# A change to a kernel

A Trainium2 kernel in raw Bass. Each change is traced through the code before it is run; then its result is given, and at the end why.

## The inputs

From the reference program:

~~~python
kernel_name = 'mk_adj_resnorm_d2_adj_r2_1b96e1'
~~~

The reference program's inputs, by name, type and shape:

~~~text
x: float32 [16, 512, 256]
adj: float32 [16, 512, 512]
nodemask: bool [16, 512]
L0_gnn_W_qkv: float32 [256, 1536]
L0_gnn_W_out: float32 [512, 256]
L0_gnn_b_out: float32 [256]
L1_gnn_Wv: float32 [256, 256]
L1_gnn_bv: float32 [256]
L1_gnn_aw: float32 [512, 1]
L1_gnn_ab: float32 [1]
L1_gnn_Wk: float32 [3, 256, 256]
L1_gnn_bk: float32 [3, 256]
~~~

## The kernel

This version passes the check below. Parts that the changes do not touch are left out, as marked.

~~~python
from contextlib import ExitStack
import concourse.bass as bass
from concourse import mybir
P = 128
F32 = mybir.dt.float32
F32R = mybir.dt.float32r
BF16 = mybir.dt.bfloat16
U8 = mybir.dt.uint8
ALU = mybir.AluOpType
ACT = mybir.ActivationFunctionType
HEADS = 8
DH = 64
GAIN = 0.33
SCORE_SCALE = DH ** -0.5
SLOPE = 0.2
EPS_NORM = 1e-5
EPS_SUM = 1e-12
MASKED = 1e30
LOWEST = -3.0e38
LAYER0_JOBS = [
    (-1, "x_transpose", 0), (-1, "x_transpose", 1), (-1, "query", 0), (-1, "key", 0),
    (0, "value", 0), (1, "value", 1), (2, "value", 2), (3, "value", 3),
    (5, "query", 1), (6, "key", 1), (13, "query", 2), (14, "key", 2), (21, "query", 3), (22, "key", 3),
    (24, "mixed_value", 0), (26, "adj_transpose", 0), (27, "adj_transpose", 1), (28, "mixed_value", 1),
    (29, "adj_transpose", 2), (30, "adj_transpose", 3),
    (34, "adj_product", 0), (34, "adj_product", 1), (35, "adj_product", 2), (35, "adj_product", 3),
    (35, "out_product", 0), (35, "out_product", 1)]
LAYER1_JOBS = [
    (4, "x1_transpose", 0), (4, "x1_transpose", 1),
    (7, "hop0", 0), (7, "hop0", 1), (8, "hop0", 2), (8, "hop0", 3), (9, "source_score", 0),
    (10, "hop12", 0), (11, "hop12", 1), (15, "hop12", 2), (16, "hop12", 3),
    (17, "diffuse2", 0), (18, "diffuse2", 1), (19, "diffuse2", 2), (20, "diffuse2", 3),
    (23, "diffuse1", 0), (23, "diffuse1", 1), (25, "diffuse1", 2), (25, "diffuse1", 3)]
LAYER0_SIDE = [(28, "edge_split", 0), (28, "edge_split", 1), (31, "edge_split", 2), (32, "edge_split", 3),
               (30, "head_split", 0), (30, "head_split", 1), (33, "head_split", 2), (35, "head_split", 3)]
LAYER1_SIDE = [(0, "moments0", 0), (1, "normalize0", 0),
               (9, "edge_score", 0), (9, "edge_score", 1), (10, "alpha_exp", 0), (10, "alpha_exp", 1),
               (11, "alpha_split", 0), (11, "alpha_split", 1), (11, "edge_score", 2), (11, "edge_score", 3),
               (12, "alpha_exp", 2), (12, "alpha_exp", 3), (13, "alpha_split", 2), (13, "alpha_split", 3),
               (21, "hop1_split", 0), (21, "hop1_split", 1), (27, "moments1", 0), (28, "normalize1", 0)]
SPLITS = ("x_transpose", "query", "key", "value", "mixed_value", "x1_transpose", "hop12",
          "edge_split", "head_split", "alpha_split", "hop1_split")
RING = 3
SLOTS = range(-1, 36)
class Plan:
    def __init__(self, layer0, layer1, offset):
        jobs = (LAYER0_JOBS if layer0 else []) + (LAYER1_JOBS if layer1 else [])
        side = (LAYER0_SIDE if layer0 else []) + (LAYER1_SIDE if layer1 else [])
        self.jobs = sorted(jobs, key=lambda j: j[0])
        self.layer0, self.layer1 = layer0, layer1
        self.slots = {slot: [j[1:] for j in self.jobs if j[0] == slot] for slot in SLOTS}
        self.side = {slot: [j[1:] for j in side if j[0] == slot] for slot in SLOTS}
        self.order = {j[1:]: n for n, j in enumerate(self.jobs)}
        self.bank = {j[1:]: (n + offset) % RING for n, j in enumerate(self.jobs)}
        split = [j for slot in SLOTS for j in self.side[slot] + self.slots[slot] if j[0] in SPLITS]
        self.split = {j: n for n, j in enumerate(split)}
FULL = Plan(True, True, 0)
FIRST = Plan(True, False, (-len(LAYER0_JOBS)) % RING)
LAST = Plan(False, True, 0)
assert len(FULL.jobs) % RING == 0
class Signal:
    def __init__(self, sem, first, full):
        self.sem, self.first, self.full = sem, first, full
    def total(self, step, count, unit=1):
        if isinstance(step, int):
            return ((0 if step == 0 else self.first + (step - 1) * self.full) + count) * unit
        assert self.first + count > 0, "a wait on a register must be on a value above zero"
        return step * (self.full * unit) + (self.first - self.full + count) * unit
    def wait(self, eng, step, count, unit=1):
        value = self.total(step, count, unit)
        if not isinstance(value, int) or value > 0:
            eng.wait_ge(self.sem, value)
def graph_layers(nc, x, adj, nodemask, w_qkv, w_out, b_out, w_v, b_v, att_w, att_b, w_k, b_k, out):
    B, N, D = x.shape
    NT = N // P
    KT = D // P
    HD = HEADS * DH
    HT = HD // P
    PAIRS = HEADS // 2
    UNITS = HEADS * NT
    HOPS = w_k.shape[0]
    BUFS = 3
    assert NT == 4 and KT == 2 and HT == 4 and HOPS == 3 and N == 512
    ctx = ExitStack()
    with ctx:
        def sb(name, shape, dt=F32):
            return ctx.enter_context(nc.sbuf_tensor(name, shape, dt))
        def sem(name):
            return ctx.enter_context(nc.semaphore(name))
        def every(name, count):
            return Signal(sem(name), count, count)
        def layer1_only(name, count):
            return Signal(sem(name), 0, count)
        x_in = sb("x_in", [P, NT, D])
        adj_in = sb("adj_in", [P, NT, N])
        mask_in = sb("mask_in", [P, N], U8)
        mix = sb("mix", [P, NT, D])
        x_hi, x_lo = sb("x_hi", [P, KT, N], F32R), sb("x_lo", [P, KT, N], F32R)
        q_hi, q_lo = sb("q_hi", [P, 2, N], F32R), sb("q_lo", [P, 2, N], F32R)
        k_hi, k_lo = sb("k_hi", [P, 2, N], F32R), sb("k_lo", [P, 2, N], F32R)
        value = sb("value", [P, NT, HEADS, 2, DH], F32R)
        mixed_hi, mixed_lo = sb("mixed_hi", [P, NT, D], F32R), sb("mixed_lo", [P, NT, D], F32R)
        column_bias = sb("column_bias", [P, N], BF16)
# ... lines 104 to 110 left out
        probs = sb("probs", [P, BUFS, N])
        turned_hi, turned_lo = sb("turned_hi", [P, NT, N], F32R), sb("turned_lo", [P, NT, N], F32R)
        heads = sb("heads", [P, HT, N])
        adj_t = sb("adj_t", [P, NT, N])
        edge_hi, edge_lo = sb("edge_hi", [P, NT, N], F32R), sb("edge_lo", [P, NT, N], F32R)
# ... lines 116 to 142 left out
        def flat(t):
            return t[:, :, :].rearrange("p a b -> p (a b)")
# ... lines 145 to 166 left out
        bank = [ctx.enter_context(nc.psum_tensor(f"job_bank{i}", [P, 512], F32)) for i in range(RING)]
        score_bank = [ctx.enter_context(nc.psum_tensor(f"score_bank{i}", [P, 512], F32)) for i in range(2)]
        turned_bank = [ctx.enter_context(nc.psum_tensor(f"turned_bank{i}", [P, 512], F32)) for i in range(2)]
        out_bank = ctx.enter_context(nc.psum_tensor("out_bank", [P, 512], F32))
        def parts(name, index):
# ... lines 172 to 174 left out
            return {
# ... lines 176 to 183 left out
                "alpha_split": lambda: (edge_hi[:, index, :], edge_lo[:, index, :]),
                "head_split": lambda: tuple(t[:, index // 2, :] for t in heads_at),
            }[name]()
        def whole(plan, name, index):
            if name == "hop1_split":
                return hop1[:, 2 * index:2 * index + 2, :]
            if name in ("edge_split", "alpha_split"):
                return edge[:, index % 2, :]
            if name == "head_split":
                return heads[:, index, :]
            b = bank[plan.bank[name, index]]
            if name == "hop12":
                return b[:, D:2 * D]
            if name == "value":
                return b[:, :].rearrange("p (h d) -> p h d", h=HEADS)
            return b[:, :]
        x_loaded = every("x_loaded", 1)
        adj_loaded = every("adj_loaded", 1)
        mask_loaded = every("mask_loaded", 1)
        mask_read = every("mask_read", 1)
        row_masks_written = every("row_masks_written", 1)
        x_bias_written = every("x_bias_written", 1)
        job_done = Signal(sem("job_done"), len(FIRST.jobs), len(FULL.jobs))
        high_written = Signal(sem("high_written"), len(FIRST.split), len(FULL.split))
        split_written = Signal(sem("split_written"), len(FIRST.split), len(FULL.split))
        scores_done = every("scores_done", UNITS)
        max_written = every("max_written", UNITS)
        exp_bias_written = every("exp_bias_written", UNITS)
        exp_written = every("exp_written", UNITS)
        inv_written = every("inv_written", UNITS)
        probs_written = every("probs_written", UNITS)
        probs_turned = every("probs_turned", UNITS)
        turned_high = every("turned_high", UNITS)
        turned_split = every("turned_split", UNITS)
        head_done = every("head_done", HEADS)
        head_low_copied = every("head_low_copied", HEADS)
        head_written = every("head_written", HEADS)
        edge_exp_written = every("edge_exp_written", NT)
        edge_written = every("edge_written", NT)
        adj_part_written = every("adj_part_written", NT)
        mix_written = every("mix_written", 2)
        moments0 = layer1_only("moments0", 2 * NT + 1)
        rstd0_written = layer1_only("rstd0_written", 1)
        x1_written = layer1_only("x1_written", NT)
        hop0_written = layer1_only("hop0_written", NT)
        edge_score_written = layer1_only("edge_score_written", NT)
        leaky_written = layer1_only("leaky_written", NT)
        alpha_exp_written = layer1_only("alpha_exp_written", NT)
        alpha_written = layer1_only("alpha_written", NT)
        alpha_sum_written = layer1_only("alpha_sum_written", NT)
# ... lines 234 to 236 left out
        y_written = layer1_only("y_written", NT)
        moments1 = layer1_only("moments1", 2 * NT + 1)
        rstd1_written = layer1_only("rstd1_written", 1)
        out_written = layer1_only("out_written", 1)
        out_stored = every("out_stored", 1)
        wqkv_loaded = sem("wqkv_loaded")
        wk_loaded = sem("wk_loaded")
# ... lines 244 to 253 left out
        def f32(t):
            return t.bitcast(F32)
        def halves(b):
            return b[:, :].rearrange("p (a d) -> p a d", a=2)
        block = ctx.enter_context(nc.Block())
        @block.sync
        def _(sp):
# ... lines 261 to 279 left out
            def loaded_once():
                sp.wait_ge(wqkv_loaded, 16 * KT)
            def load_graph(s, plan):
# ... lines 283 to 297 left out
                if not isinstance(s, int) or s > 0:
                    job_done.wait(sp, s - 1, plan.order["adj_transpose", NT - 1] + 1)
                else:
                    sp.wait_ge(setup_dve, SETUP_DVE_STEPS)
                sp.dma_start(adj_in[:, :, :], adj[bass.ds(s, 1)].rearrange("b (t p) n -> p (b t) n", p=P)
                             ).then_inc(adj_loaded.sem, 16)
            def store_graph(s, g):
                loaded_once()
                out_written.wait(sp, s, 1)
                sp.dma_start(out[bass.ds(g, 1)].rearrange("b (t p) d -> p (b t) d", p=P), y[:, :, :]
                             ).then_inc(out_stored.sem, 16)
# ... lines 309 to 318 left out
        def _(pe):
            def split_product(dst, pairs, first=True):
                for n, (a_hi, a_lo, b_hi, b_lo) in enumerate(pairs):
                    nc.tensor.matmul(dst, a_hi, b_hi, start=(n == 0), stop=False)
                    nc.tensor.matmul(dst, a_hi, b_lo, start=False, stop=False)
                    last = nc.tensor.matmul(dst, a_lo, b_hi, start=False, stop=(n == len(pairs) - 1))
                return last
            pe.wait_ge(ident_written, 1)
            pe.wait_ge(setup_dve, MASK_ROWS_STEP)
            nc.tensor.transpose(bank[0][:, 0:B * NT], mask_rows, ident[0:B * NT, 0:B * NT]).then_inc(setup_pe, 1)
            pe.wait_ge(setup_act, 2)
            for t in range(HT):
                for c in range(KT):
# ... lines 332 to 334 left out
            last.then_inc(setup_pe, 1)
            pe.wait_ge(wv_loaded, 16)
            for t in range(KT):
                for c in range(KT):
                    last = nc.tensor.transpose(score_bank[0][:, t * D + c * P:t * D + (c + 1) * P],
                                               wv_raw[:, c, t * P:(t + 1) * P], ident[:, :])
            last.then_inc(setup_pe, 1)
            pe.wait_ge(setup_dve, PROJ_READY_STEP)
            for c in range(KT):
                for t in range(HT):
# ... lines 345 to 354 left out
            last.then_inc(setup_pe, 1)
            pe.wait_ge(setup_dve, SETUP_DVE_STEPS)
            def bank_read(plan, name, index):
                if name in SPLITS:
                    return split_written, plan.split[name, index] + 1
                return {"adj_transpose": edge_exp_written, "adj_product": adj_part_written,
                        "out_product": mix_written, "hop0": hop0_written, "source_score": edge_score_written,
                        "diffuse2": hop1_written, "diffuse1": hops_summed
                        }[name], NT if name == "source_score" else index + 1
            def begin(plan, s, name, index):
                n = plan.order[name, index] - RING
                if n >= 0:
                    signal, count = bank_read(plan, *plan.jobs[n][1:])
                    signal.wait(pe, s, count)
                elif not isinstance(s, int) or s > 0:
                    signal, count = bank_read(FULL, *LAYER0_JOBS[n][1:])
                    signal.wait(pe, s - 1, count)
                return bank[plan.bank[name, index]]
            def split_ready(plan, s, name, index):
                split_written.wait(pe, s, plan.split[name, index] + 1)
            def tile(index):
                return slice(index * P, (index + 1) * P)
            def job(plan, s, name, index):
                done = job_done.sem
                b = begin(plan, s, name, index)
                if name in ("x_transpose", "x1_transpose", "adj_transpose"):
                    if index == 0:
                        if name == "x_transpose":
                            x_loaded.wait(pe, s, 1, 16)
                        elif name == "adj_transpose":
                            adj_loaded.wait(pe, s, 1, 16)
                        else:
                            x1_written.wait(pe, s, NT)
                    src = {"x_transpose": x_in, "x1_transpose": x1, "adj_transpose": adj_in}[name]
                    for t in range(NT):
# ... lines 390 to 424 left out
                elif name == "source_score":
                    last = split_product(b[:, :], [(wsrc_hi[:, t, :], wsrc_lo[:, t, :], x1_hi[:, t, :], x1_lo[:, t, :])
                                                   for t in range(KT)])
                elif name == "hop12":
                    last = split_product(b[:, :], [(x1_hi[:, t, tile(index)], x1_lo[:, t, tile(index)],
                                                    w12_hi[:, t, :], w12_lo[:, t, :]) for t in range(KT)])
                elif name == "diffuse2":
                    if index == 0:
                        split_ready(plan, s, "hop12", NT - 1)
                        split_ready(plan, s, "alpha_split", NT - 1)
                    last = split_product(b[:, 0:D + 2], [(edge_hi[:, j, tile(index)], edge_lo[:, j, tile(index)],
                                                          hop_hi[:, j, :], hop_lo[:, j, :]) for j in range(NT)])
                elif name == "diffuse1":
                    if index == 0:
                        split_ready(plan, s, "hop1_split", 1)
                    last = split_product(b[:, 0:D], [(edge_hi[:, j, tile(index)], edge_lo[:, j, tile(index)],
                                                      hop_hi[:, j, 0:D], hop_lo[:, j, 0:D]) for j in range(NT)])
                last.then_inc(done, 1)
            def score(s, plan, u):
                h, i = divmod(u, NT)
                pair, rows = h // 2, slice((h % 2) * DH, (h % 2 + 1) * DH)
                if i == 0 and h % 2 == 0:
                    split_ready(plan, s, "key", pair)
                max_written.wait(pe, s, u - 1)
                split_product(score_bank[u % 2][:, :],
                              [(q_hi[rows, pair % 2, tile(i)], q_lo[rows, pair % 2, tile(i)],
                                k_hi[rows, pair % 2, :], k_lo[rows, pair % 2, :])]).then_inc(scores_done.sem, 1)
            def turn(s, u):
                probs_written.wait(pe, s, u + 1)
                turned_split.wait(pe, s, u - 1)
                for j in range(NT):
                    last = nc.tensor.transpose(turned_bank[u % 2][:, tile(j)], probs[:, u % BUFS, tile(j)], ident[:, :])
                last.then_inc(probs_turned.sem, 1)
            def weigh(s, plan, h):
                if h == 0:
                    split_ready(plan, s, "value", NT - 1)
                head_written.wait(pe, s, h)
                turned_split.wait(pe, s, NT * h + NT)
                for j in range(NT):
                    both = value[:, j, h, :, :].rearrange("p a d -> p (a d)")
                    nc.tensor.matmul(out_bank[:, :], both, turned_hi[:, j, :], start=(j == 0), stop=False)
                    last = nc.tensor.matmul(out_bank[:, :], both, turned_lo[:, j, :], start=False, stop=(j == NT - 1))
                last.then_inc(head_done.sem, 1)
            def step(s, plan):
                for slot in SLOTS:
                    if plan.layer0 and 0 <= slot < UNITS:
                        score(s, plan, slot)
                    for name, index in plan.slots[slot]:
                        job(plan, s, name, index)
                    if plan.layer0 and slot % NT == 2 and 0 <= slot // NT - 1 < HEADS:
                        weigh(s, plan, slot // NT - 1)
                    if plan.layer0 and 0 <= slot - 2 < UNITS:
                        turn(s, slot - 2)
            step(0, FIRST)
            with pe.Fori(1, B) as s:
                step(s, FULL)
            step(B, LAST)
        @block.scalar
        def _(act):
            for t in range(KT):
                act.wait_ge(wqkv_loaded, 16 * KT)
                cols = wqkv_raw[t].rearrange("p (h i d) -> p i h d", h=HEADS, i=3)
                nc.scalar.activation(wvh[:, t, :].rearrange("p (h d) -> p h d", h=HEADS), cols[:, 2], ACT.Copy
                                     ).then_inc(setup_act, 1)
            for t in range(KT):
                cols = wqkv_raw[t].rearrange("p (h i d) -> p i h d", h=HEADS, i=3)
                for i in range(3):
                    nc.scalar.activation(wqkv_hi[:, t, i, :].rearrange("p (h d) -> p h d", h=HEADS), cols[:, i],
                                         ACT.Copy).then_inc(setup_hi, 1)
            act.wait_ge(wk_loaded, 16 * KT)
            for t in range(KT):
                nc.scalar.activation(w12_hi[:, t, :].rearrange("p (k d) -> p k d", k=2), wk_raw[:, t, 1:3, :],
                                     ACT.Copy).then_inc(setup_hi, 1)
            for t in range(KT):
                act.wait_ge(setup_dve, ATT_PROJ_STEP)
                nc.scalar.activation(w0_hi[:, t, 0:D], wk_raw[:, t, 0, :], ACT.Copy).then_inc(setup_hi, 1)
                nc.scalar.activation(w0_hi[:, t, D:D + 2], att_proj[:, t, :], ACT.Copy).then_inc(setup_hi, 1)
                nc.scalar.activation(wsrc_hi[:, t, :], src_rep[:, t, :], ACT.Copy).then_inc(setup_hi, 1)
                nc.scalar.activation(wmix_hi[:, t, :], wmix_raw[:, t, :], ACT.Copy).then_inc(setup_hi, 1)
            for t in range(HT):
                nc.scalar.activation(wout_hi[:, t, :], wout[:, t, :], ACT.Copy).then_inc(setup_hi, 1)
            act.wait_ge(setup_dve, SETUP_DVE_STEPS)
            def split(plan, s, name, index):
                if name in plan_banks:
                    job_done.wait(act, s, plan.order[name, index] + 1)
                elif name == "edge_split":
                    edge_written.wait(act, s, index + 1)
                    if index == 0 and plan.layer1:
                        job_done.wait(act, s, plan.order["diffuse1", NT - 1] + 1)
                elif name == "alpha_split":
                    alpha_written.wait(act, s, index + 1)
                elif name == "hop1_split":
                    hop1_written.wait(act, s, 2 * index + 2)
                    job_done.wait(act, s, plan.order["diffuse2", NT - 1] + 1)
                elif name == "head_split":
                    head_written.wait(act, s, 2 * index + 2)
                    scores_done.wait(act, s, UNITS - 2 * NT if index < 2 else UNITS)
                if name == "mixed_value":
                    b = bank[plan.bank[name, index]]
# ... lines 524 to 533 left out
            plan_banks = {name for _, name, _ in LAYER0_JOBS + LAYER1_JOBS}
            def job(plan, s, name, index):
                if name in SPLITS:
                    split(plan, s, name, index)
                elif name == "adj_transpose":
                    b = bank[plan.bank[name, index]]
                    job_done.wait(act, s, plan.order[name, index] + 1)
                    nc.scalar.activation(adj_t[:, index, :], b[:, :], ACT.Copy)
                    if index >= 2:
                        split_written.wait(act, s, plan.split["edge_split", index - 2] + 1)
                    nc.scalar.activation(edge[:, index % 2, :], b[:, :], ACT.Exp, scale=-1.0
                                         ).then_inc(edge_exp_written.sem, 1)
                elif name == "edge_score":
                    job_done.wait(act, s, plan.order["source_score", 0] + 1)
                    hop0_written.wait(act, s, NT)
                    if index >= 2:
                        split_written.wait(act, s, plan.split["alpha_split", index - 2] + 1)
                    nc.scalar.activation(edge[:, index % 2, :], bank[plan.bank["source_score", 0]][:, :], ACT.Identity,
                                         bias=target_score[:, index:index + 1]).then_inc(edge_score_written.sem, 1)
                elif name == "alpha_exp":
                    leaky_written.wait(act, s, index + 1)
                    nc.scalar.activation(edge[:, index % 2, :], edge[:, index % 2, :], ACT.Exp
                                         ).then_inc(alpha_exp_written.sem, 1)
            def exponent(s, u):
                i, half = u % NT, probs[:, u % BUFS, :]
                exp_bias_written.wait(act, s, u + 1)
                nc.scalar.activation(half, half, ACT.Exp, bias=exp_bias[:, u % 2:u % 2 + 1],
                                     scale=row_scale[:, i:i + 1], accum_out=row_sum[:, i:i + 1]
                                     ).then_inc(exp_written.sem, 1)
            def turned(ap_of, u):
                return ap_of[:, :, (u % NT) * P:(u % NT + 1) * P]
            def split_turned(s, u):
                probs_turned.wait(act, s, u + 1)
                head_done.wait(act, s, u // NT)
                nc.scalar.activation(turned(turned_hi, u), turned_bank[u % 2][:, :].rearrange("p (j i) -> p j i", j=NT),
                                     ACT.Copy).then_inc(turned_high.sem, 1)
            def take_head(s, h):
                rows = slice((h % 2) * DH, (h % 2 + 1) * DH)
                head_done.wait(act, s, h + 1)
                nc.scalar.activation(heads[rows, h // 2, :], out_bank[DH:2 * DH, :], ACT.Copy
                                     ).then_inc(head_low_copied.sem, 1)
            def step(s, plan):
                for slot in SLOTS:
                    if plan.layer0 and 0 <= slot < UNITS:
                        exponent(s, slot)
                    if plan.layer0 and slot % NT == 3 and 0 <= slot // NT - 1 < HEADS:
                        take_head(s, slot // NT - 1)
                    for name, index in plan.side[slot] + plan.slots[slot]:
                        job(plan, s, name, index)
                    if plan.layer0 and 0 <= slot - 2 < UNITS:
                        split_turned(s, slot - 2)
            step(0, FIRST)
            with act.Fori(1, B) as s:
                step(s, FULL)
            step(B, LAST)
        @block.vector
        def _(dve):
            setup = [0]
            def link(instruction):
                setup[0] += 1
                instruction.then_inc(setup_dve, 1)
                dve.wait_ge(setup_dve, setup[0])
            dve.wait_ge(mask_rows_loaded, 16)
            link(nc.vector.tensor_copy(mask_rows, mask_rows_u8))
            assert setup[0] == MASK_ROWS_STEP
            dve.wait_ge(small_loaded, 16 * 5)
            for t in range(KT):
# ... lines 601 to 609 left out
            dve.wait_ge(setup_pe, 2)
            for t in range(HT):
                link(nc.vector.tensor_copy(wvh_t[:, t, :], bank[1 + t // 2][:, (t % 2) * D:(t % 2 + 1) * D]))
            dve.wait_ge(setup_pe, 3)
# ... lines 614 to 657 left out
            def masks(s):
                exp_written.wait(dve, s, 0)
                col = mask_col[:, bass.ds(s * NT, NT)]
                nc.vector.tensor_copy(row_mask[:, :], col)
                nc.vector.tensor_scalar(row_scale[:, :], col, SCORE_SCALE, None, ALU.mult)
                nc.vector.tensor_scalar(row_neg_scale[:, :], col, -SCORE_SCALE, None, ALU.mult
                                        ).then_inc(row_masks_written.sem, 1)
                mask_loaded.wait(dve, s, 1, 16)
                nc.vector.tensor_scalar(column_bias[:, :], mask_in[:, :], -1.0, MASKED, ALU.add, ALU.mult
                                        ).then_inc(mask_read.sem, 1)
                mask_read.wait(dve, s, 1)
                row_masks_written.wait(dve, s, 1)
            def score_max(s, u):
                i = u % NT
                scores_done.wait(dve, s, u + 1)
                probs_turned.wait(dve, s, u - 1 if u < 2 else u - 2)
                nc.vector.memset(wait_carrier[:, :], 0.0)
                nc.vector.tensor_tensor_reduce(
                    out=probs[:, u % BUFS, :], in0=score_bank[u % 2][:, :], in1=column_bias[:, :], scale=1.0,
                    scalar=LOWEST, op0=ALU.add, op1=ALU.max, accum_out=row_max[:, u % 2:u % 2 + 1]
                ).then_inc(max_written.sem, 1)
                max_written.wait(dve, s, u + 1)
                nc.vector.tensor_tensor(exp_bias[:, u % 2:u % 2 + 1], row_max[:, u % 2:u % 2 + 1],
                                        row_neg_scale[:, i:i + 1], ALU.mult).then_inc(exp_bias_written.sem, 1)
            def invert_sum(s, u):
                i = u % NT
                exp_written.wait(dve, s, u + 1)
                nc.vector.reciprocal(row_inv[:, i:i + 1], row_sum[:, i:i + 1]).then_inc(inv_written.sem, 1)
            def split_turned(s, u):
                cols = slice((u % NT) * P, (u % NT + 1) * P)
                turned_high.wait(dve, s, u + 1)
                nc.vector.tensor_tensor(turned_lo[:, :, cols], turned_bank[u % 2][:, :].rearrange("p (j i) -> p j i", j=NT),
                                        f32(turned_hi[:, :, cols]), ALU.subtract).then_inc(turned_split.sem, 1)
            def take_head(s, h):
                rows = slice((h % 2) * DH, (h % 2 + 1) * DH)
                head_low_copied.wait(dve, s, h + 1)
                nc.vector.tensor_tensor(heads[rows, h // 2, :], out_bank[0:DH, :], heads[rows, h // 2, :], ALU.add
                                        ).then_inc(head_written.sem, 1)
            def moments(s, src, written, stats, mean, var, signal):
                for t in range(NT):
                    written(t)
                    nc.vector.bn_stats(stats[:, t, :], src[:, t, :]).then_inc(signal.sem, 1)
                signal.wait(dve, s, NT)
                nc.vector.memset(wait_carrier[:, :], 0.0)
                for t in range(NT):
                    nc.vector.bn_aggr(mean[:, t, :], stats[:, t, :]).then_inc(signal.sem, 1)
                signal.wait(dve, s, 2 * NT)
                nc.vector.tensor_scalar(var[:, :], mean[:, :, 1], EPS_NORM, None, ALU.add).then_inc(signal.sem, 1)
            def split(plan, s, name, index):
                high_written.wait(dve, s, plan.split[name, index] + 1)
                if name == "mixed_value":
                    b = bank[plan.bank[name, index]]
# ... lines 710 to 717 left out
                nc.vector.tensor_tensor(low, whole(plan, name, index), f32(high), ALU.subtract
                                        ).then_inc(split_written.sem, 1)
            def normalize(s, src, dst, mean, rstd, written):
                for t in range(NT):
                    nc.vector.tensor_scalar(dst[:, t, :], src[:, t, :], mean[:, t, 0:1], rstd[:, t:t + 1],
                                            ALU.subtract, ALU.mult).then_inc(written, 1)
            def job(plan, s, name, index):
                if name in SPLITS:
                    split(plan, s, name, index)
# ... lines 727 to 731 left out
                elif name == "moments1":
                    moments(s, y, lambda t: y_written.wait(dve, s, t + 1), stats1, mean1, var1, moments1)
                elif name == "normalize1":
                    rstd1_written.wait(dve, s, 1)
# ... lines 736 to 765 left out
                elif name == "diffuse2":
# ... lines 767 to 774 left out
                    nc.vector.scalar_tensor_tensor(
                        out=hop1[:, index, :], in0=b[:, 0:D], scalar=alpha_inv[:, index:index + 1],
                        in1=hop1[:, index, :], op0=ALU.mult, op1=ALU.add).then_inc(hop1_written.sem, 1)
                elif name == "diffuse1":
                    job_done.wait(dve, s, plan.order[name, index] + 1)
                    nc.vector.scalar_tensor_tensor(
                        out=y[:, index, :], in0=bank[plan.bank[name, index]][:, 0:D],
                        scalar=alpha_inv[:, index:index + 1], in1=y[:, index, :], op0=ALU.mult, op1=ALU.add
                    ).then_inc(hops_summed.sem, 1)
                    hops_summed.wait(dve, s, index + 1)
                    nc.vector.scalar_tensor_tensor(out=y[:, index, :], in0=y[:, index, :], scalar=0.0,
                                                   in1=x1[:, index, :], op0=ALU.max, op1=ALU.add
                                                   ).then_inc(y_written.sem, 1)
            def step(s, plan):
                if plan.layer0:
                    masks(s)
                for slot in SLOTS:
                    if plan.layer0 and 0 <= slot < UNITS:
                        score_max(s, slot)
                    if plan.layer0 and 0 <= slot - 1 < UNITS:
                        invert_sum(s, slot - 1)
                    if plan.layer0 and slot % NT == 3 and 0 <= slot // NT - 1 < HEADS:
                        take_head(s, slot // NT - 1)
                    for name, index in plan.side[slot] + plan.slots[slot]:
                        job(plan, s, name, index)
                    if plan.layer0 and 0 <= slot - 2 < UNITS:
                        split_turned(s, slot - 2)
            step(0, FIRST)
            with dve.Fori(1, B) as s:
                step(s, FULL)
            step(B, LAST)
        @block.gpsimd
        def _(pool):
            nc.gpsimd.memset(ones, 1.0).then_inc(const_written, 1)
            pool.wait_ge(const_written, 1)
            nc.gpsimd.affine_select(out=ident[:, :], in_=ones, compare_op=ALU.is_equal, fill=0.0, base=0,
                                    pattern=[[-1, P]], channel_multiplier=1).then_inc(ident_written, 1)
            pool.wait_ge(small_loaded, 16 * 5)
            pool.wait_ge(setup_dve, SETUP_DVE_STEPS)
            def reciprocal_root(s, moments, rstd, var, signal):
                moments.wait(pool, s, 2 * NT + 1)
                nc.gpsimd.tensor_tensor(rstd[:, :], var[:, :], neg_half[:, :], ALU.pow).then_inc(signal.sem, 1)
            def normalize(s, u):
                i = u % NT
                inv_written.wait(pool, s, u + 1)
                nc.gpsimd.tensor_tensor(probs[:, u % BUFS, :], probs[:, u % BUFS, :],
                                        row_inv[:, i:i + 1].broadcast_to([P, N]), ALU.mult
                                        ).then_inc(probs_written.sem, 1)
            def add_bias(s, plan, t):
                if t == 0:
                    x_loaded.wait(pool, s, 1, 16)
                    if plan.layer1:
                        x1_written.wait(pool, s, NT)
                last = nc.gpsimd.tensor_tensor(mix[:, t, :], x_in[:, t, :], b_out_all[:, :], ALU.add)
                if t == NT - 1:
                    last.then_inc(x_bias_written.sem, 1)
            def step(s, plan):
                for slot in SLOTS:
                    if plan.layer0 and 0 <= slot - 1 < UNITS:
                        normalize(s, slot - 1)
                    if plan.layer0 and 5 <= slot < 5 + NT:
                        add_bias(s, plan, slot - 5)
                    for name, index in plan.side[slot] + plan.slots[slot]:
                        half = edge[:, index % 2, :]
                        if name == "moments0":
                            reciprocal_root(s, moments0, rstd0, var0, rstd0_written)
                        elif name == "moments1":
                            reciprocal_root(s, moments1, rstd1, var1, rstd1_written)
                        elif name == "alpha_exp":
                            alpha_exp_written.wait(pool, s, index + 1)
                            nc.gpsimd.tensor_tensor(half, half, adj_t[:, index, :], ALU.mult
                                                    ).then_inc(alpha_written.sem, 1)
                        elif name == "adj_transpose":
                            edge_exp_written.wait(pool, s, index + 1)
                            nc.gpsimd.tensor_tensor(half, half, adj_t[:, index, :], ALU.add
                                                    ).then_inc(edge_written.sem, 1)
            step(0, FIRST)
            with pool.Fori(1, B) as s:
                step(s, FULL)
            step(B, LAST)
MASK_ROWS_STEP = 1
PROJ_READY_STEP = MASK_ROWS_STEP + 4 + 2 + 1 + 1 + 4 + 1
ATT_PROJ_STEP = PROJ_READY_STEP + 1 + 2 + 2 + 2
SETUP_DVE_STEPS = ATT_PROJ_STEP + 6 + 2 + 8 + 4 + 2 + 3
_INS = ['x', 'adj', 'nodemask', 'L0_gnn_W_qkv', 'L0_gnn_W_out', 'L0_gnn_b_out', 'L1_gnn_Wv', 'L1_gnn_bv',
        'L1_gnn_aw', 'L1_gnn_ab', 'L1_gnn_Wk', 'L1_gnn_bk']
def kernel(**inputs):
# ... lines 862 to 864 left out
    from concourse.bass_utils import run_bass_kernel_spmd as _run
    nc = _bacc.Bacc("TRN2", target_bir_lowering=False, num_devices=1)
    arrays, args = {}, []
    for name in _INS:
        a = _np.ascontiguousarray(inputs[name])
        arrays[f"in_{name}_dram"] = a
        args.append(nc.dram_tensor(f"in_{name}_dram", a.shape, _mybir.dt.from_np(a.dtype), kind="ExternalInput").ap())
    shape = inputs["x"].shape
    args.append(nc.dram_tensor("out_0_dram", shape, _mybir.dt.float32, kind="ExternalOutput").ap())
# ... lines 874 to 877 left out
~~~

## The check

Each version is built for the chip and then run in the instruction-level simulator with its race detector on. The run must end, and the outputs must be finite and agree with the reference within bounds. A version can fail by a data race, a semaphore race, a deadlock, NaN or inf, wrong values, a read of memory that it has not written, or a refusal by the build. The simulator fills memory that was never written with NaN and refuses most reads of bytes that still belong to an earlier tile. The race detector takes semaphore waits and drains, with what follows from them, as order. Queue order serves between TensorE's matmuls and transposes, except in the row-tile case below; on another engine it does not order a compute instruction's write after an earlier compute instruction's read, whatever the distance. It also counts as data races, when nothing orders them, two engines on one PSUM bank and 32-partition quadrant, reads included; two matmuls from different row tiles of one tiling mode into one bank and quadrant; and two Pool instructions in which different Q7 cores both read or both write the same 16 partitions, the cores being counted from each operand's start partition. A wait on an engine's compute instruction covers its earlier compute instructions. Most reads of SBUF or PSUM bytes last written under another tensor's name are refused, padding included.

## Change 1, to the kernel above

~~~diff
--- before.py
+++ after.py
@@ -18,30 +18,31 @@
 MASKED = 1e30
 LOWEST = -3.0e38
 LAYER0_JOBS = [
-    (-1, "x_transpose", 0), (-1, "x_transpose", 1), (-1, "query", 0), (-1, "key", 0),
+    (-3, "x_transpose", 0), (-3, "x_transpose", 1), (-2, "query", 0), (-2, "key", 0),
     (0, "value", 0), (1, "value", 1), (2, "value", 2), (3, "value", 3),
     (5, "query", 1), (6, "key", 1), (13, "query", 2), (14, "key", 2), (21, "query", 3), (22, "key", 3),
-    (24, "mixed_value", 0), (26, "adj_transpose", 0), (27, "adj_transpose", 1), (28, "mixed_value", 1),
-    (29, "adj_transpose", 2), (30, "adj_transpose", 3),
-    (34, "adj_product", 0), (34, "adj_product", 1), (35, "adj_product", 2), (35, "adj_product", 3),
-    (35, "out_product", 0), (35, "out_product", 1)]
+    (26, "mixed_value", 0), (27, "mixed_value", 1),
+    (28, "adj_transpose", 0), (29, "adj_transpose", 1), (30, "adj_transpose", 2), (31, "adj_transpose", 3),
+    (34, "adj_product", 0), (35, "adj_product", 1), (35, "adj_product", 2), (35, "adj_product", 3),
+    (37, "out_product", 0), (37, "out_product", 1)]
 LAYER1_JOBS = [
-    (4, "x1_transpose", 0), (4, "x1_transpose", 1),
+    (3, "x1_transpose", 0), (4, "x1_transpose", 1),
     (7, "hop0", 0), (7, "hop0", 1), (8, "hop0", 2), (8, "hop0", 3), (9, "source_score", 0),
-    (10, "hop12", 0), (11, "hop12", 1), (15, "hop12", 2), (16, "hop12", 3),
+    (10, "hop12", 0), (11, "hop12", 1), (12, "hop12", 2), (15, "hop12", 3),
     (17, "diffuse2", 0), (18, "diffuse2", 1), (19, "diffuse2", 2), (20, "diffuse2", 3),
-    (23, "diffuse1", 0), (23, "diffuse1", 1), (25, "diffuse1", 2), (25, "diffuse1", 3)]
-LAYER0_SIDE = [(28, "edge_split", 0), (28, "edge_split", 1), (31, "edge_split", 2), (32, "edge_split", 3),
-               (30, "head_split", 0), (30, "head_split", 1), (33, "head_split", 2), (35, "head_split", 3)]
+    (23, "diffuse1", 0), (24, "diffuse1", 1), (25, "diffuse1", 2), (25, "diffuse1", 3)]
+LAYER0_SIDE = [(30, "edge_split", 0), (31, "edge_split", 1), (32, "edge_split", 2), (33, "edge_split", 3),
+               (29, "head_split", 0), (29, "head_split", 1), (33, "head_split", 2), (36, "head_split", 3)]
 LAYER1_SIDE = [(0, "moments0", 0), (1, "normalize0", 0),
-               (9, "edge_score", 0), (9, "edge_score", 1), (10, "alpha_exp", 0), (10, "alpha_exp", 1),
-               (11, "alpha_split", 0), (11, "alpha_split", 1), (11, "edge_score", 2), (11, "edge_score", 3),
-               (12, "alpha_exp", 2), (12, "alpha_exp", 3), (13, "alpha_split", 2), (13, "alpha_split", 3),
-               (21, "hop1_split", 0), (21, "hop1_split", 1), (27, "moments1", 0), (28, "normalize1", 0)]
+               (10, "edge_score", 0), (10, "edge_score", 1), (11, "alpha_exp", 0), (11, "alpha_exp", 1),
+               (12, "alpha_split", 0), (12, "alpha_split", 1), (12, "edge_score", 2), (12, "edge_score", 3),
+               (13, "alpha_exp", 2), (13, "alpha_exp", 3), (14, "alpha_split", 2), (14, "alpha_split", 3),
+               (21, "hop1_split", 0), (22, "hop1_split", 1), (27, "moments1", 0), (28, "normalize1", 0)]
 SPLITS = ("x_transpose", "query", "key", "value", "mixed_value", "x1_transpose", "hop12",
           "edge_split", "head_split", "alpha_split", "hop1_split")
 RING = 3
-SLOTS = range(-1, 36)
+SLOTS = range(-3, 38)
+UNITS_END = 32
 class Plan:
     def __init__(self, layer0, layer1, offset):
         jobs = (LAYER0_JOBS if layer0 else []) + (LAYER1_JOBS if layer1 else [])
@@ -52,7 +53,10 @@
         self.side = {slot: [j[1:] for j in side if j[0] == slot] for slot in SLOTS}
         self.order = {j[1:]: n for n, j in enumerate(self.jobs)}
         self.bank = {j[1:]: (n + offset) % RING for n, j in enumerate(self.jobs)}
-        split = [j for slot in SLOTS for j in self.side[slot] + self.slots[slot] if j[0] in SPLITS]
+        self.taken = {slot: [] for slot in SLOTS}
+        for slot, *j in self.jobs:
+            self.taken[slot + 1 if 0 <= slot < UNITS_END else slot].append(tuple(j))
+        split = [j for slot in SLOTS for j in self.side[slot] + self.taken[slot] if j[0] in SPLITS]
         self.split = {j: n for n, j in enumerate(split)}
 FULL = Plan(True, True, 0)
 FIRST = Plan(True, False, (-len(LAYER0_JOBS)) % RING)
@@ -80,7 +84,7 @@
     UNITS = HEADS * NT
     HOPS = w_k.shape[0]
     BUFS = 3
-    assert NT == 4 and KT == 2 and HT == 4 and HOPS == 3 and N == 512
+    assert UNITS == UNITS_END and NT == 4 and KT == 2 and HT == 4 and HOPS == 3 and N == 512
     ctx = ExitStack()
     with ctx:
         def sb(name, shape, dt=F32):
@@ -215,7 +219,7 @@
         probs_turned = every("probs_turned", UNITS)
         turned_high = every("turned_high", UNITS)
         turned_split = every("turned_split", UNITS)
-        head_done = every("head_done", HEADS)
+        half_done = every("half_done", 2 * HEADS)
         head_low_copied = every("head_low_copied", HEADS)
         head_written = every("head_written", HEADS)
         edge_exp_written = every("edge_exp_written", NT)
@@ -455,26 +459,30 @@
                 for j in range(NT):
                     last = nc.tensor.transpose(turned_bank[u % 2][:, tile(j)], probs[:, u % BUFS, tile(j)], ident[:, :])
                 last.then_inc(probs_turned.sem, 1)
-            def weigh(s, plan, h):
-                if h == 0:
+            def weigh(s, plan, h, half):
+                if h == 0 and half == 0:
                     split_ready(plan, s, "value", NT - 1)
-                head_written.wait(pe, s, h)
-                turned_split.wait(pe, s, NT * h + NT)
+                if half == 0:
+                    head_written.wait(pe, s, h)
+                turned_split.wait(pe, s, NT * h + 2 * half + 2)
+                cols = slice(half * 2 * P, (half + 1) * 2 * P)
                 for j in range(NT):
                     both = value[:, j, h, :, :].rearrange("p a d -> p (a d)")
-                    nc.tensor.matmul(out_bank[:, :], both, turned_hi[:, j, :], start=(j == 0), stop=False)
-                    last = nc.tensor.matmul(out_bank[:, :], both, turned_lo[:, j, :], start=False, stop=(j == NT - 1))
-                last.then_inc(head_done.sem, 1)
+                    nc.tensor.matmul(out_bank[:, cols], both, turned_hi[:, j, cols], start=(j == 0), stop=False)
+                    last = nc.tensor.matmul(out_bank[:, cols], both, turned_lo[:, j, cols], start=False,
+                                            stop=(j == NT - 1))
+                last.then_inc(half_done.sem, 1)
             def step(s, plan):
                 for slot in SLOTS:
+                    if plan.layer0 and 0 <= slot - 2 < UNITS:
+                        turn(s, slot - 2)
                     if plan.layer0 and 0 <= slot < UNITS:
                         score(s, plan, slot)
                     for name, index in plan.slots[slot]:
                         job(plan, s, name, index)
-                    if plan.layer0 and slot % NT == 2 and 0 <= slot // NT - 1 < HEADS:
-                        weigh(s, plan, slot // NT - 1)
-                    if plan.layer0 and 0 <= slot - 2 < UNITS:
-                        turn(s, slot - 2)
+                    h, half = divmod(slot - 5, NT)
+                    if plan.layer0 and half % 2 == 0 and 0 <= h < HEADS:
+                        weigh(s, plan, h, half // 2)
             step(0, FIRST)
             with pe.Fori(1, B) as s:
                 step(s, FULL)
@@ -564,22 +572,22 @@
                 return ap_of[:, :, (u % NT) * P:(u % NT + 1) * P]
             def split_turned(s, u):
                 probs_turned.wait(act, s, u + 1)
-                head_done.wait(act, s, u // NT)
+                half_done.wait(act, s, u // 2 - 1)
                 nc.scalar.activation(turned(turned_hi, u), turned_bank[u % 2][:, :].rearrange("p (j i) -> p j i", j=NT),
                                      ACT.Copy).then_inc(turned_high.sem, 1)
             def take_head(s, h):
                 rows = slice((h % 2) * DH, (h % 2 + 1) * DH)
-                head_done.wait(act, s, h + 1)
+                half_done.wait(act, s, 2 * h + 2)
                 nc.scalar.activation(heads[rows, h // 2, :], out_bank[DH:2 * DH, :], ACT.Copy
                                      ).then_inc(head_low_copied.sem, 1)
             def step(s, plan):
                 for slot in SLOTS:
+                    if plan.layer0 and slot % NT == 0 and 0 <= slot // NT - 2 < HEADS:
+                        take_head(s, slot // NT - 2)
+                    for name, index in plan.side[slot] + plan.taken[slot]:
+                        job(plan, s, name, index)
                     if plan.layer0 and 0 <= slot < UNITS:
                         exponent(s, slot)
-                    if plan.layer0 and slot % NT == 3 and 0 <= slot // NT - 1 < HEADS:
-                        take_head(s, slot // NT - 1)
-                    for name, index in plan.side[slot] + plan.slots[slot]:
-                        job(plan, s, name, index)
                     if plan.layer0 and 0 <= slot - 2 < UNITS:
                         split_turned(s, slot - 2)
             step(0, FIRST)
@@ -791,14 +799,14 @@
                 for slot in SLOTS:
                     if plan.layer0 and 0 <= slot < UNITS:
                         score_max(s, slot)
-                    if plan.layer0 and 0 <= slot - 1 < UNITS:
-                        invert_sum(s, slot - 1)
-                    if plan.layer0 and slot % NT == 3 and 0 <= slot // NT - 1 < HEADS:
-                        take_head(s, slot // NT - 1)
-                    for name, index in plan.side[slot] + plan.slots[slot]:
+                    if plan.layer0 and 0 <= slot - 3 < UNITS:
+                        split_turned(s, slot - 3)
+                    if plan.layer0 and slot % NT == 0 and 0 <= slot // NT - 2 < HEADS:
+                        take_head(s, slot // NT - 2)
+                    for name, index in plan.side[slot] + plan.taken[slot]:
                         job(plan, s, name, index)
-                    if plan.layer0 and 0 <= slot - 2 < UNITS:
-                        split_turned(s, slot - 2)
+                    if plan.layer0 and 0 <= slot < UNITS:
+                        invert_sum(s, slot)
             step(0, FIRST)
             with dve.Fori(1, B) as s:
                 step(s, FULL)
@@ -830,11 +838,11 @@
                     last.then_inc(x_bias_written.sem, 1)
             def step(s, plan):
                 for slot in SLOTS:
-                    if plan.layer0 and 0 <= slot - 1 < UNITS:
-                        normalize(s, slot - 1)
+                    if plan.layer0 and 0 <= slot < UNITS:
+                        normalize(s, slot)
                     if plan.layer0 and 5 <= slot < 5 + NT:
                         add_bias(s, plan, slot - 5)
-                    for name, index in plan.side[slot] + plan.slots[slot]:
+                    for name, index in plan.side[slot] + plan.taken[slot]:
                         half = edge[:, index % 2, :]
                         if name == "moments0":
                             reciprocal_root(s, moments0, rstd0, var0, rstd0_written)
~~~

### Trace

1. The diff, in order.
   - Job tables: new slots for x_transpose, query, key, mixed_value, adj_transpose, adj_product, out_product, x1_transpose, hop12, diffuse1 and most side jobs. SLOTS becomes -3..37.
   - Plan: `taken` places a job's consumers one slot after PE when 0 <= slot < 32, else in the same slot. `split` is numbered from side + taken.
   - `head_done` (8 per step) becomes `half_done` (16).
   - PE: turn comes before score. weigh runs per 256-column half of `out_bank`, at slots 5+4h and 7+4h.
   - ACT: take_head at 4h+8, jobs before exponent, a new half_done wait.
   - DVE: split_turned at u+3, take_head at 4h+8, invert_sum(u) at the end of slot u.
   - Pool: normalize(u) at slot u, jobs from `taken`.

2. Job numbering. FULL sorts to xT 0,1; q0 2; k0 3; value 4-7; x1T 8,9; q1 10; k1 11; hop0 12-15; source 16; hop12_0..2 17-19; q2 20; k2 21; hop12_3 22; diffuse2 23-26; q3 27; k3 28; diffuse1 29-32; mixed 33,34; adjT 35-38; adj_product 39-42; out 43,44. That is 45 jobs, and 45 % 3 = 0. FIRST has 26 with offset 1, so its last job sits in bank 26 % 3 = 2 and the ring continues. At step 0 the adj load's wait is on 20: in FIRST adjT3 is number 19, so 20 is right. The last three of LAYER0_JOBS are also the last three of FULL, as `begin` needs.

3. Can `begin` stall on a bank whose consumer comes later? Job n needs job n-3 taken no later than PE's slot. Tight cases: hop0_3 (slot 8) needs hop0_0, taken at 8; adj_product 3 (35) needs adj_product 0, taken at 34; out_product 0 (37) needs adj_product 1, taken at 35. DVE at slot 8 first needs score(8), which PE issues before its jobs. Others have equal or more room: diffuse1_3 (25) needs number 29, taken at 24.

4. hop12_2 moved from 15 to 12 and waits for `edge_score_written` 4. ACT issues edge_score 2 and 3 at slot 12, after alpha_split 0 and 1. Those need Pool's alpha products of slot 11, behind normalize(11), which needs DVE's invert_sum(11). DVE's low halves at slot 12 need score_max(12), hence score(12), issued ahead of hop12_2. take_head(1) at slot 12 needs weigh(1,1), PE slot 11. No cycle.

5. Does Pool now form a cycle? normalize(u) waits for invert_sum(u), the last DVE action of slot u, so no ACT or DVE job of slot u may need a Pool job of slot u. alpha_split 0,1 at 12 use Pool's slot 11; 2,3 at 14 use slot 13. edge_split 0..3 at 30..33 use Pool's adds at 29..32. normalize0 at 1 and normalize1 at 28 use roots of slots 0 and 27. Each is one slot earlier. The omitted part of DVE's `job` cannot be checked for further Pool waits.

6. The edge ring. adjT2 is taken at 31 and waits for edge_split 0, issued at 30; adjT3 at 32 waits for edge_split 1, at 31. Side jobs precede taken jobs on both engines. For overwriting alpha data, adjT0's `job_done` follows PE's `split_ready(plan, s, "alpha_split", NT - 1)`, so DVE's reads are finished.

7. hop1_split. Index 1 needs `hop1_written` 4. diffuse2_3 runs on PE at 20 and is taken by DVE at 21, after side jobs; index 1 moved to 22, so the low half is not queued ahead of its source. Index 0 needs two, taken at 18 and 19. diffuse1_0 at 23 follows.

8. Turn pipeline. At PE slot u+2, turn(u) needs probs_written u+1 (Pool slot u) and turned_split u-1, whose last unit u-2 is split by DVE at u+1. ACT copies at u+2 and DVE subtracts at u+3. For u=31 these are slots 33, 33 and 34, before weigh(7,1) at 35. Turned banks are rewritten only after the split of unit u-2.

9. Is `half_done.wait(act, s, u // 2 - 1)` enough for turned_hi? Unit u = 4h+2·half+k overwrites columns read by weigh(h-1, half), whose count is 2(h-1)+half+1 = u//2-1. For u=5 the wait is 1, weigh(0,0); for u=31 it is 14, weigh(6,1). At a step start u=0 gives 16s-1, exactly weigh(7,0) of the previous step; the assertion sees 16-1 > 0. turned_lo follows through `turned_high`. Exact.

10. weigh operands: half 0 of h=0 waits for turned_split 2 and reads columns 0:256; half 1 waits for 4 and reads 256:512. The value splits finish at slot 4, before 5.

11. Does the second `start=(j == 0)` in `out_bank` damage half 0? The Trainium skill's PSUM page says first_mm clears written-bits over the whole bank and quadrants, not data, and that two open groups conflict. Here half 0's eight matmuls are all issued before half 1 starts, and nothing is added to half 0 afterwards. Its data stays. The next head's half 0 waits `head_written` h; DVE takes head h-1 at slot 4h+4, PE weighs at 4h+5. Readers wait for 2h+2, so no engine reads the bank between halves.

12. Softmax scalars. exponent(u+4) rewrites row_sum only after score_max(u+4), later on DVE than invert_sum(u), whose completion it covers. invert_sum(u+4) rewrites row_inv after score_max(u+4) waited for probs_turned u+2, so turn(u+1) and Pool's normalize(u) are done. exp_bias has two slots, and DVE now waits for exponent(u) at each slot's end. The probs ring across a step: unit 0 takes buffer 0, last held by unit 30, and waits for 32s-1; unit 1 takes unit 31's buffer and waits for 32s.

13. Heads and projections. head_split 0,1 at 29 need heads 0..3, taken by slot 20, and 24 scores. Index 2 at 33 needs head 5, taken at 28, and 32 scores; index 3 at 36 follows take_head(7) at 36 on both engines. out_product comes at 37. q1/k1 are taken at 6/7, before score(8); k2 at 15 before 16; k3 at 23 before 24. query 2's overwrite of pair 0 follows scores 0..7 on PE through `job_done`.

14. Split counters: ACT and DVE both walk side + taken, the order in which `split` was numbered, so high_written and split_written indices agree. The omitted lines of `parts`, `split` and `load_graph` remain unseen, as does any leftover use of `head_done`.

15. No fault emerges in the printed lines. The riskiest new access is turned_hi's rewrite while the other half is still being weighed; `half_done.wait(act, s, u // 2 - 1)` closes it with the exact count. The slot moves keep every cross-engine producer ahead of its consumer. A pass is forecast, with residual risk in a slot cycle through omitted lines.

Verdict before the run: it passes the check (chance of passing: 86 in 100).

### Result

The version passed the check.

## Why change 1 passed

A near version deadlocked:

~~~text
DeadlockException: Deadlock detected!
simulate(): machine quiescent with 7 timeline(s) still parked — deadlock:
  Core 0: DVE waits for ACT, ACT waits for DVE.
  The program has branches, so an instruction said to be still to come may never run.
  Core 0: DVE is stuck at I-3991 (TensorTensor, kernel.py:726): high_written (Sem107) is 47 and must be >= 48. ACT I-2432 (Activation, kernel.py:541) adds 1 on each pass of its loop, and ACT is stuck in that loop at I-2726; 47 more instructions would add to it.
[cut]
~~~

From that version to this one:

~~~diff
--- before.py
+++ after.py
@@ -38,5 +38,5 @@
                (12, "alpha_split", 0), (12, "alpha_split", 1), (12, "edge_score", 2), (12, "edge_score", 3),
                (13, "alpha_exp", 2), (13, "alpha_exp", 3), (14, "alpha_split", 2), (14, "alpha_split", 3),
-               (21, "hop1_split", 0), (21, "hop1_split", 1), (27, "moments1", 0), (28, "normalize1", 0)]
+               (21, "hop1_split", 0), (22, "hop1_split", 1), (27, "moments1", 0), (28, "normalize1", 0)]
 SPLITS = ("x_transpose", "query", "key", "value", "mixed_value", "x1_transpose", "hop12",
           "edge_split", "head_split", "alpha_split", "hop1_split")
~~~

The riskiest effect of the deferral is a consumer that lands in the same slot as a side job that needs it. Hunk 2's `self.taken` moves `diffuse2` 3 (PE slot 20) to slot 21 on ACT and DVE, and both run `plan.side[slot] + plan.taken[slot]`, side jobs first.

`hop1_split` 1 needs `hop1_written.wait(act, s, 2 * index + 2)`, a count of 4, and the fourth increment is DVE's `diffuse2` 3 in slot 21. The line `(22, "hop1_split", 1)` puts the split one slot later, so DVE has issued its source first. Index 0 needs only 2, from slots 18 and 19, so it may stay at 21.

With `(21, "hop1_split", 1)`, DVE takes the split ahead of `diffuse2` 3 and waits for `high_written`, while ACT waits for `hop1_written` 4 before it writes that high half. The message fits: FIRST has 24 splits, and in that version `hop1_split` 1 is number 23 of FULL counted from 0, so in the first loop pass the value needed is 24 + 23 + 1 = 48, and 47 is reached. ACT's I-2726 is likely its side of the same split. The rule comes from the code: each queue waits in program order.

On a chip. No chip run of this version is shown, and a pass in the simulator leaves that open.

The trace in hindsight. Step 7 decided the case: it put `diffuse2` 3 at slot 21 after the side jobs and saw that index 1 had moved to 22, "so the low half is not queued ahead of its source". The near run shows exactly that failure. Step 15 instead ranked the `turned_hi` rewrite as riskiest; its count is right, but it is not what the near run broke. The result settles, for the simulator, the doubts left open in steps 5 and 14: further Pool waits in DVE's `job`, the hidden lines of `parts`, `split` and `load_graph`, and a leftover `head_done`. The forecast of a pass took them to be harmless, and step 15 named omitted lines as its residual risk.

To carry over. When a change defers a job's consumers by a slot while side jobs run first in each slot, check for each side job that the last increment it waits for from another job is issued on the other queue in an earlier slot, or earlier in the same slot, and count that wait.
